# A change to a kernel

A Trainium2 kernel in raw Bass. Each change is traced through the code before it is run; then its result is given, and at the end why.

## The inputs

From the reference program:

~~~python
kernel_name = 'mk_adaln_attn_ffn_d2_seqx_r4_e9ee0b'
~~~

The reference program's inputs, by name, type and shape:

~~~text
x: float32 [32, 64, 256]
itok_B_0_7: int32 [32]
itok_B_0_2: int32 [32]
itok_B_0_8: int32 [32]
L0_cond_weight: float32 [8, 256, 256]
L0_cond_bias: float32 [8, 256]
L0_attn_wqkv: float32 [256, 3072]
L0_attn_wo: float32 [1024, 256]
L0_cond2_Wi0: float32 [5, 256, 1024]
L0_cond2_Wi1: float32 [5, 256, 1024]
L0_cond2_Wo: float32 [5, 1024, 256]
L0_cond2_sWi0: float32 [256, 1024]
L0_cond2_sWi1: float32 [256, 1024]
L0_cond2_sWo: float32 [1024, 256]
L0_cond2_g0: float32 [512, 256]
L0_cond2_g1: float32 [256, 2]
L0_ffn_router_weight: float32 [8, 256]
L0_ffn_router_bias: float32 [8]
L0_ffn_gate_up_proj: float32 [8, 1024, 256]
L0_ffn_gate_up_proj_bias: float32 [8, 1024]
L0_ffn_down_proj: float32 [8, 256, 512]
L0_ffn_down_proj_bias: float32 [8, 256]
L1_cond_wi: float32 [1024, 256]
L1_cond_wo: float32 [256, 1024]
L1_cond_common_wi_a: float32 [16, 256]
L1_cond_common_wi_b: float32 [1024, 16]
L1_cond_common_wo_a: float32 [16, 1024]
L1_cond_common_wo_b: float32 [256, 16]
L1_cond_experts_wi_a: float32 [8, 16, 256]
L1_cond_experts_wi_b: float32 [8, 1024, 16]
L1_cond_experts_wo_a: float32 [8, 16, 1024]
L1_cond_experts_wo_b: float32 [8, 256, 16]
L1_attn_W_attn: float32 [768, 256]
L1_attn_b_attn: float32 [768]
L1_attn_W_proj: float32 [256, 256]
L1_attn_b_proj: float32 [256]
L1_cond2_W1: float32 [10, 256, 64]
L1_cond2_b1: float32 [10, 64]
L1_cond2_W2: float32 [10, 64, 256]
L1_cond2_b2: float32 [10, 256]
L1_cond2_gamma: float32 [10, 256]
L1_cond2_beta: float32 [10, 256]
L1_ffn_W: float32 [256, 256]
L1_ffn_b: float32 [256]
L1_ffn_V_r: float32 [256, 32]
L1_ffn_C: float32 [256, 32]
~~~

## The kernel

This version passes the check below. Parts that the changes do not touch are left out, as marked.

~~~python
from contextlib import ExitStack
import numpy as np
import concourse.bass as bass
from concourse import mybir
F32 = mybir.dt.float32
F32R = mybir.dt.float32r
I32 = mybir.dt.int32
ALU = mybir.AluOpType
ACT = mybir.ActivationFunctionType
AX = mybir.AxisListType
P = 128
B, S, D = 32, 64, 256
N = B * S
KT = D // P
PAIRS = N // P
TB = 512
NTB = N // TB
HEADS = 16
HD0 = 64
HD1 = D // HEADS
QF = HEADS * HD0
# ... lines 22 to 25 left out
SLOTS = 4
BLOCKS = (B + E2 * (SLOTS - 1)) // SLOTS
EM, IM = 8, 512
# ... lines 29 to 35 left out
def bcast(ap, axis, n):
    ap = ap.unsqueeze(axis)
    shape = list(ap.shape)
    shape[axis] = n
    return ap.to_broadcast(shape)
def wait(eng, sem, value):
    if isinstance(value, int) and value <= 0:
        return
    eng.wait_ge(sem, value)
def live(p):
    return not isinstance(p, int) or 0 <= p < PAIRS
LEAD, TAIL = 3, 3
def pipeline(eng, step):
    for i in range(-2, LEAD):
        step(i, i % 2)
    trips = (PAIRS - 2 - LEAD) // 2
    with eng.Fori(0, trips) as t:
        for u in range(2):
            step(t * 2 + (LEAD + u), (LEAD + u) % 2)
    for i in range(LEAD + 2 * trips, PAIRS + TAIL):
        step(i, i % 2)
# ... lines 57 to 59 left out
        def sb(name, shape, dt=F32, c=ctx, side=None):
            return c.enter_context(nc.sbuf_tensor(name, shape, dt, side=side))
        def sem(name, kept=False):
            s = nc.alloc_semaphore(name=name)
            if not kept:
                used.append(s)
            return s
# ... lines 67 to 71 left out
        banks = [ctx.enter_context(nc.psum_tensor(f"bank{k}", [P, 512], F32)) for k in range(8)]
        xT = sb("xT", [P, KT, N + SLOTS * S])
        ident = sb("ident", [P, P])
        mask = sb("mask", [P, S])
# ... lines 76 to 107 left out
            zT = sb("zT", [P, KT, N], F32, c0, "right")
# ... lines 109 to 111 left out
        n_w, n_in = attention1_tensors(sb, sem, c1)
# ... lines 113 to 118 left out
    for dst, name, done in zip(w, ("c2_Wi0", "c2_Wi1", "c2_Wo"), sems):
        sp.dma_start(dst[:, :, :], io[name][bass.ds(e, 1), :, :].rearrange("e (k p) n -> p (e k) n", p=P)).then_inc(done, 16)
def attention0(nc, io, banks, sb0, sem, xT, ident, mask, cols, samp, samp_i, oh_sub, oh_lora, oh_lang,
               oh_lang10, slot_sample, block_expert, b_ws, b_w):
    with ExitStack() as c:
        def sb(name, shape, dt=F32):
            return sb0(name, shape, dt, c)
# ... lines 126 to 137 left out
        rc = [sb(f"rc{k}", [P, 512]) for k in range(2)]
        rs = [sb(f"rs{k}", [P, 512]) for k in range(2)]
        qk = [sb(f"qk{k}", [P, 2 * QF]) for k in range(2)]
        v = [sb(f"v{k}", [P, QF]) for k in range(2)]
        qT = sb("qT", [P, HEADS // 2, P])
        kpad = sb("kpad", [P, HEADS // 2, 2, P])
        sc = sb("sc", [P, HEADS, S])
        ex = sb("ex", [P, HEADS, S])
        mx = sb("mx", [P, HEADS])
        sm = sb("sm", [P, HEADS])
        ri = sb("ri", [P, HEADS])
        pr = sb("pr", [P, HEADS, P])
        prT = sb("prT", [P, HEADS, P])
        ctxT = sb("ctxT", [P, QF // P, P])
        same = ctxT[0:1, :, :].rearrange("p k n -> p (k n)").rearrange("p (a b) -> p a b", b=B)
# ... lines 153 to 186 left out
        with nc.Block() as block:
# ... lines 188 to 195 left out
                def step(i, par):
                    p = i + 2
                    if not live(p):
                        return
                    wait(sp, a_cond, p - 1)
                    for s in range(2):
                        e = sp.value_load(samp_i[0:1, 0, bass.ds(p * 2 + s, 1)], min_val=0, max_val=E0 - 1)
                        sp.dma_start(wsub[par][:, s, :, :], io["c0_wT"][bass.ds(e, 1), :, :].rearrange(
                            "e (k p) o -> p (e k) o", p=P)).then_inc(a_w[par], 16)
                    if isinstance(p, int) and p == 0:
                        for n in range(3):
                            sp.dma_start(w3[n], io["a0_wqkv"][:, n * QF:(n + 1) * QF].rearrange(
                                "(k p) n -> p k n", p=P)).then_inc(a_w3[n], 16)
                        sp.dma_start(wo[:, :, :], io["a0_wo"].rearrange("(k p) n -> p k n", p=P)).then_inc(a_wo, 16)
                        for n in rt:
                            sp.dma_start(rt[n][:], io["rt_" + n]).then_inc(a_route, 16)
# ... lines 212 to 223 left out
                def step(i, par):
                    if isinstance(i, int) and i == 0:
                        pool.wait_ge(a_whi, 3)
                        pool.tensor_tensor(w3_2[2][1][:, :, :], w3[2], w3_2[2][0][:, :, :].bitcast(F32),
                                           ALU.subtract).then_inc(a_wvlo, 1)
                    p = i + 2
                    if live(p):
                        wait(pool, a_cond, p - 1)
                        pool.tensor_copy(xs[par][:, :, :], xT[:, :, bass.ds(p * P, P)]).then_inc(a_xs, 1)
                    for half in range(2):
                        if live(i):
                            if half == 0:
                                wait(pool, a_tq_ready, 4 * (i - 2) + 4)
                            for c2 in range(2):
                                n = 4 * i + 2 * half + c2
                                wait(pool, a_rope, n + 1)
                                ch = 2 * half + c2
                                pool.tensor_tensor(qk[par][:, ch * 512:(ch + 1) * 512], rc[c2][:, :],
                                                   rs[c2][:, :], ALU.add).then_inc(a_add, 1)
                        if half == 0 and live(i - 2):
                            wait(pool, a_rec, i - 1)
                            if isinstance(i, int) and i == 2:
                                pool.wait_ge(a_zero, 3)
                            wait(pool, a_tp_ready, 4 * (i - 3) + 4)
                            if live(i):
                                pool.wait_ge(a_add, 4 * i + 2)
                            if live(i + 2):
                                pool.wait_ge(a_xs, i + 3)
                            pool.tensor_tensor(pr[0:S, :, 0:S], ex[0:S, :, :], bcast(ri[0:S, :], 2, S), ALU.mult).then_inc(a_p0, 1)
                            pool.wait_ge(a_p0, i - 1)
                            pool.tensor_tensor(pr[S:P, :, S:P], ex[S:P, :, :], bcast(ri[S:P, :], 2, S), ALU.mult).then_inc(a_p, 1)
                            pool.wait_ge(a_p, i - 1)
# ... lines 256 to 420 left out
            def _(dve):
# ... lines 422 to 456 left out
                    then(dve.tensor_tensor(hit[:, :, :], hit[:, :, :], rt["sm"][:, :, :], ALU.mult))
# ... lines 458 to 476 left out
                def step(i, par):
# ... lines 478 to 512 left out
                    if live(i - 1):
                        p = i - 1
                        wait(dve, a_exp, p)
                        for f in range(4):
                            dve.wait_ge(a_s_ready, 4 * p + f + 1)
                            for s in range(2):
                                rows = slice(S * s, S * s + S)
                                last = dve.tensor_tensor(
# ... lines 521 to 532 left out
    return t if isinstance(t, bass.AP) else t[tuple(slice(None) for _ in t.shape)]
# ... lines 534 to 537 left out
def gated_ffn(nc, io, banks, sb0, sem, xT, eo, sT, slot_sample, block_expert, ws, b_w, g_w, g_in):
    with ExitStack() as c:
        def sb(name, shape, dt=F32):
            return sb0(name, shape, dt, c)
        SW = SLOTS * S
# ... lines 543 to 558 left out
        def piece(t, q):
            w = t[q // 2]
            half = w.shape[1] // 2
            return w[:, (q % 2) * half:(q % 2 + 1) * half, :]
        with nc.Block() as block:
# ... lines 564 to 580 left out
            def _(pool):
                def gather(v):
                    for j in range(SLOTS):
                        s = pool.value_load(slot_sample[0:1, bass.ds(v * SLOTS + j, 1)], min_val=0, max_val=B + SLOTS - 1)
                        last = pool.tensor_copy(xg[:, :, j * S:(j + 1) * S], xT[:, :, bass.ds(s * S, S)])
# ... lines 586 to 698 left out
            def _(dve):
# ... lines 700 to 703 left out
                def scatter(u, par, j):
# ... lines 705 to 708 left out
                    for o in range(KT):
                        last = dve.tensor_copy(eo[:, o, bass.ds(s * S, S)], banks[4 + 2 * par + o][:, j * S:(j + 1) * S])
                    if j == SLOTS - 1:
                        last.then_inc(b_o, 1)
                def store(u, par, j):
# ... lines 714 to 716 left out
                    for o in range(KT):
                        last = dve.tensor_copy(sT[:, o, bass.ds((u - BLOCKS) * SW, SW)], banks[4 + 2 * par + o][:, 0:SW])
# ... lines 719 to 769 left out
def mix(nc, io, banks, sb0, sem, eo, sT, hh, hl, lgT, weights, g_w, g_in):
    ws, wh, wl, m_w, m_whi, m_wlo = weights
    with ExitStack() as c:
        def sb(name, shape, dt=F32):
            return sb0(name, shape, dt, c)
# ... lines 775 to 779 left out
        zs = sb("zs", [P, B])
# ... lines 781 to 794 left out
        with nc.Block() as block:
# ... lines 796 to 832 left out
            def _(act):
# ... lines 834 to 840 left out
                for t in range(NTB):
                    act.wait_ge(g_l, t + 1)
                    last = act.activation(lgT[:, t * TB:(t + 1) * TB], banks[2 + t][0:EM, :], ACT.Copy)
# ... lines 844 to 874 left out
def mixture(nc, io, banks, sb0, sem, hh, hl, lgT, ident, weights, acc):
    ws, wh, wl, m_w, m_whi, m_wlo = weights
    with ExitStack() as c:
        def sb(name, shape, dt=F32):
            return sb0(name, shape, dt, c)
# ... lines 880 to 900 left out
        def steps(two_experts, eng, peel=0):
            two_experts(0)
            with eng.Fori(1, EM // 2 - peel) as t:
                two_experts(t)
            for t in range(EM // 2 - peel, EM // 2):
                two_experts(t)
        def last(t, par):
            return isinstance(t, int) and t * 2 + par == EM - 1
        with nc.Block() as block:
# ... lines 910 to 917 left out
            def _(pe):
# ... lines 919 to 927 left out
                def bias(tb):
                    pe.wait_ge(m_ct, 2 if tb == 0 else PAIRS // 4)
                    wait(pe, m_b, 2 * (tb - 1))
                    for b in range(2):
                        for tt in range(2):
                            at = (4 * tb + 2 * b + tt) * P
# ... lines 934 to 945 left out
                def down(n, par, wpar, b):
                    pe.wait_ge(m_al, n * JT + JT)
                    wait(pe, m_d, 2 * (n - 2) + b + 1)
                    for tt in range(2):
                        at = (2 * b + tt) * P
# ... lines 951 to 988 left out
            def _(act):
# ... lines 990 to 994 left out
                def two_experts(t):
                    for par in range(2):
                        for tb in range(NTB):
                            n = (t * 2 + par) * NTB + tb
                            for j in range(JT):
# ... lines 1000 to 1008 left out
                                if isinstance(m, int) and 3 <= m < 3 + NTB:
                                    act.wait_ge(m_b_ready, m - 2)
                                    for b in range(2):
                                        at = 4 * (m - 3) + 2 * b
# ... lines 1013 to 1026 left out
            def _(dve):
# ... lines 1028 to 1070 left out
                def add_down(e, n, tb, b):
# ... lines 1072 to 1075 left out
                    for tt in range(2):
                        t = 4 * tb + 2 * b + tt
                        last = dve.scalar_tensor_tensor(
# ... lines 1079 to 1109 left out
def attention1_tensors(sb, sem, c):
    w = {n: sb("n_" + n, s, F32, c) for n, s in dict(
        wat=[P, KT, 3 * D], bv=[P, D], wp=[P, KT, D], bp=[P, KT],
        bat=[P, 4],
        fac=[P, 2, S],
        hm=[P, P // HD1]).items()}
    return w, sem("n_in")
# ... lines 1117 to 1123 left out
def lora_ffn(nc, io, banks, sb0, sem, xT, zT, acc, ident, oh_lora, n_w, n_in):
    with ExitStack() as c:
        def sb(name, shape, dt=F32):
            return sb0(name, shape, dt, c)
# ... lines 1128 to 1153 left out
        FW, FO = KT * 2, FT // 2
# ... lines 1155 to 1168 left out
        def steps(two, eng):
            two(0)
            with eng.Fori(1, NTB // 2) as t:
                two(t)
        def first(u):
            return isinstance(u, int) and u == 0
        with nc.Block() as block:
            @block.sync
            def _(sp):
                sp.dma_start(eia[:, :, :], io["l_eiaT"].rearrange("(k p) n -> p k n", p=P)).then_inc(l_e[0], 16)
                sp.dma_start(eib[:, :], io["l_eibT"]).then_inc(l_e[1], 16)
                for dst, name in ((cia, "l_cia"), (cib, "l_cibT"), (coa, "l_coa"), (cob, "l_cobT")):
                    sp.dma_start(dst[:, :], io[name]).then_inc(l_small, 16)
# ... lines 1182 to 1187 left out
            def _(pe):
# ... lines 1189 to 1197 left out
                for n in range(FW + FO):
# ... lines 1199 to 1204 left out
                    else:
                        for g in range(2):
                            at = (2 * (n - FW) + g) * P
                            mm = pe.matmul(banks[4 + n % 4][:, g * D:(g + 1) * D], coa[:, at:at + P], cob[:, :],
# ... lines 1209 to 1219 left out
                def up(u, f):
                    m = FT * u + f
                    if isinstance(m, int) and m < 2:
                        pe.wait_ge(l_lowl, m + 1)
                    wait(pe, l_hl, m - 1)
                    at = bass.ds(u * TB, TB)
                    for k in range(KT):
                        mm3(pe, banks[f % 2][:, :], [w[:, k, f * P:(f + 1) * P] for w in wi2],
                            [x[:, k, at] for x in x2], k == 0, False)
                    if f == 0 and isinstance(u, int):
                        pe.wait_ge(l_lowl, u + 1)
                    mm3(pe, banks[f % 2][:, :], [w[:, f * P:(f + 1) * P] for w in eib2], [x[:, at] for x in low2],
                        False, True).then_inc(l_h_ready, 1)
                def second(u, par, f):
                    pe.wait_ge(l_hl, FT * u + (f + 1))
                    if f == 0:
                        if isinstance(u, int) and u < 2:
# ... lines 1237 to 1265 left out
                steps(two, pe)
# ... lines 1267 to 1269 left out
            def _(pool):
                for n, (src, (hi, lo), _) in enumerate(pieces):
                    pool.wait_ge(l_wh, n + 1)
                    pool.tensor_tensor(whole(lo), src, whole(hi).bitcast(F32), ALU.subtract).then_inc(l_wl, 1)
            @block.scalar
            def _(act):
                def split(n):
# ... lines 1277 to 1281 left out
                    act.activation(whole(hi), src, ACT.Copy).then_inc(l_wh, 1)
                for n in range(XN):
# ... lines 1284 to 1286 left out
                    act.activation(x_piece(x2[0], n), x_piece(xT, n), ACT.Copy).then_inc(l_xh, 1)
                for n in range(2, 2 + FW + FO):
                    split(n)
                for t in range(NTB):
                    act.wait_ge(l_low, t + 1)
                    act.activation(low2[0][:, t * TB:(t + 1) * TB], low[t % 2][:, :], ACT.Copy).then_inc(l_lowh, 1)
                split(2 + FW + FO)
                split(3 + FW + FO)
                def lowo_hi(u):
                    act.wait_ge(l_lo, u + 1)
                    wait(act, l_o_ready, u)
                    act.activation(lowo2[0][:, :], low[0][:, :], ACT.Copy).then_inc(l_loh, 1)
# ... lines 1299 to 1306 left out
                steps(two, act)
                lowo_hi(NTB - 1)
            @block.vector
            def _(dve):
                def x_lo(n):
                    dve.wait_ge(l_xh, n + 1)
                    dve.tensor_tensor(x_piece(x2[1], n), x_piece(xT, n), x_piece(x2[0], n).bitcast(F32),
                                      ALU.subtract).then_inc(l_xl, 1)
                for n in range(XN):
                    dve.wait_ge(l_s_ready, n + 1)
                    at = x_piece(xT, n)
                    dve.tensor_tensor(at, banks[n % 4][:, :], at, ALU.add).then_inc(l_x, 1)
# ... lines 1319 to 1321 left out
                for n in range(FW + FO):
# ... lines 1323 to 1327 left out
                    at = fold((wi, wo), n)
# ... lines 1329 to 1331 left out
                    dve.scalar_tensor_tensor(at, bank, 2.0, at, ALU.mult, ALU.add).then_inc(l_f, 1)
                for t in range(NTB):
# ... lines 1334 to 1336 left out
                    dve.tensor_tensor(by(low[t % 2][:, :]), by(banks[t][:, :]),
                                      bcast(oh_lora[:, t * (TB // S):(t + 1) * (TB // S)], 2, S), ALU.mult).then_inc(l_low, 1)
                    dve.wait_ge(l_lowh, t + 1)
                    at = slice(t * TB, (t + 1) * TB)
                    dve.tensor_tensor(low2[1][:, at], low[t % 2][:, :], low2[0][:, at].bitcast(F32),
                                      ALU.subtract).then_inc(l_lowl, 1)
                def mask(u, par):
# ... lines 1344 to 1347 left out
                    dve.tensor_tensor(by(low[0][:, :]), by(banks[2 + par][:, :]),
                                      bcast(oh_lora[:, bass.ds(u * (TB // S), TB // S)], 2, S), ALU.mult).then_inc(l_lo, 1)
                def lowo_lo(u):
                    dve.wait_ge(l_loh, u + 1)
                    dve.tensor_tensor(lowo2[1][:, :], low[0][:, :], lowo2[0][:, :].bitcast(F32),
                                      ALU.subtract).then_inc(l_lol, 1)
                def store(u, par):
                    dve.wait_ge(l_o_ready, u + 1)
                    for o in range(KT):
                        last = dve.tensor_copy(zT[:, o, bass.ds(u * TB, TB)], banks[4 + 2 * par + o][:, :])
                    last.then_inc(l_o, 1)
                def two(t):
                    for par in range(2):
                        u = t * 2 + par
                        for f in range(FT):
                            if f == 1 and not first(u):
                                lowo_lo(u - 1)
                            dve.wait_ge(l_hh, FT * u + (f + 1))
                            dve.scalar_tensor_tensor(hid2[f % 2][1][:, :], banks[f % 2][:, :], 0.0,
                                                     hid2[f % 2][0][:, :].bitcast(F32), ALU.max, ALU.subtract).then_inc(l_hl, 1)
                            if f == 0 and not first(u):
                                mask(u - 1, 1 - par)
                            if f == 2 and not first(u):
                                store(u - 1, 1 - par)
                steps(two, dve)
                mask(NTB - 1, 1)
                lowo_lo(NTB - 1)
                store(NTB - 1, 1)
def attention1(nc, io, banks, sb0, sem, xT, zT, ident, mask, n_w, n_in, f_w, f_in):
# ... lines 1377 to 1563 stand in the diff
        wt=[P, KT, D], vr=[32, D], ct=[32, D], fb=[P, KT], ones=[P, P]).items()}
    return w, sem("f_in")
def load_adapter(sp, io, w, f_in):
    for n, name in (("b1", "f_b1"), ("vr", "f_vrT"), ("ct", "f_cT"), ("fb", "f_b"), ("ones", "f_ones")):
        sp.dma_start(w[n][:, :], io[name]).then_inc(f_in, 16)
    sp.dma_start(w["tab"][:, :, :], io["f_tab"]).then_inc(f_in, 16)
    for n, name in (("w1", "f_w1"), ("w2", "f_w2"), ("wt", "f_wT")):
        sp.dma_start(w[n][:, :, :], io[name].rearrange("(k p) n -> p k n", p=P)).then_inc(f_in, 16)
def adapter_ffn(nc, io, banks, sb0, sem, xT, oh_lang, oh_lang10, out, w, f_in):
    with ExitStack() as c:
        def sb(name, shape, dt=F32):
            return sb0(name, shape, dt, c)
        def halves(name, shape):
            return [sb(f"f_{name}_{part}", shape, F32R) for part in ("hi", "lo")]
        FB = 256
        NB = N // FB
        BS = FB // S
        b1, w2, tab, wt, vr, ct, fb, ones = (w[n] for n in ("b1", "w2", "tab", "wt", "vr", "ct", "fb", "ones"))
        ones_r = sb("f_ones_r", [P, P], F32R)
        w1_2, w2_2, wt_2 = (halves(n, list(w[n].shape)) for n in ("w1", "w2", "wt"))
        ps = sb("f_ps", [P, 3, KT, B])
        x2 = [halves(f"x{k}", [P, KT, FB]) for k in range(2)]
        h = [sb(f"f_h{k}", [P, FB]) for k in range(LT)]
# ... lines 1587 to 1603 left out
        def steps(eng, step):
            for i in range(4):
                step(i, i % 2)
            with eng.Fori(2, NB // 2) as t:
                for par in range(2):
                    step(t * 2 + par, par)
            for i in range(NB, NB + 3):
                step(i, i % 2)
        def on(i):
            return not isinstance(i, int) or 0 <= i < NB
        def tokens(i):
            return bass.ds(i * FB, FB)
        def by(ap):
            return ap.rearrange("p k (b n) -> p k b n", n=S)
        def of(what, i):
            return bcast(ps[:, what, :, bass.ds(i * BS, BS)], 3, S)
        def both(bank):
            return bank[:, :].rearrange("p (k n) -> p k n", k=KT)
        with nc.Block() as block:
            @block.sync
            def _(sp):
                def step(i, par):
                    if on(i - 3):
                        sp.wait_ge(f_o, i - 2)
                        sp.dma_start(out[:, tokens(i - 3)].rearrange("(k p) n -> p k n", p=P),
                                     xT[:, :, tokens(i - 3)]).then_inc(f_st, 16)
                steps(sp, step)
                sp.wait_ge(f_st, 16 * NB)
            @block.tensor
            def _(pe):
                pe.wait_ge(f_in, 144)
                for k in range(KT):
                    mm = pe.matmul(banks[7][:, k * D:(k + 1) * D], vr[:, k * P:(k + 1) * P], ct[:, :], start=True, stop=True)
                mm.then_inc(f_w_ready, 1)
                for what in range(3):
                    for k in range(KT):
                        at = (what * KT + k) * B
                        mm = pe.matmul(banks[6][:, at:at + B], tab[:, what, k * P:(k + 1) * P], oh_lang10[:, :],
# ... lines 1642 to 1657 left out
                def step(i, par):
                    if on(i):
                        if isinstance(i, int) and i == 0:
# ... lines 1661 to 1664 left out
                    if on(i - 1):
# ... lines 1666 to 1671 left out
                    if on(i - 3):
                        pe.wait_ge(f_nl, i - 2)
                        if isinstance(i, int) and i < 5:
# ... lines 1675 to 1682 left out
                    if on(i):
                        if isinstance(i, int) and i == 0:
# ... lines 1685 to 1687 left out
                    if on(i - 1):
# ... lines 1689 to 1692 left out
                    if on(i):
                        adapter(i, par, 1)
                steps(pe, step)
            @block.scalar
            def _(act):
                act.wait_ge(f_in, 144)
                def x_hi(i, par):
                    wait(act, f_a_ready, i - 1)
                    act.activation(x2[par][0][:, :, :], xT[:, :, tokens(i)], ACT.Copy).then_inc(f_xh, 1)
                x_hi(0, 0)
                act.activation(w1_2[0][:, :, :], w["w1"][:, :, :], ACT.Copy).then_inc(f_whi, 1)
                act.activation(w2_2[0][:, :, :], w2[:, :, :], ACT.Copy).then_inc(f_whi, 1)
                act.activation(ones_r[:, :], ones[:, :], ACT.Copy)
                act.wait_ge(f_w, 1)
                act.activation(wt_2[0][:, :, :], wt[:, :, :], ACT.Copy).then_inc(f_whi, 1)
# ... lines 1708 to 1711 left out
                def h_hi(i, j):
                    act.wait_ge(f_hm, LT * i + (j + 1))
                    act.activation(h2[j][0][:, :], h[j][:, :], ACT.Copy).then_inc(f_hh, 1)
                def step(i, par):
                    if on(i):
                        relu(i, 0, par)
                        relu(i, 1, par)
                        h_hi(i, 0)
                    if on(i - 1):
                        act.wait_ge(f_r, i)
                        wait(act, f_m_ready, i - 1)
                        act.activation(r2[0][:, :, :], r[1 - par][:, :, :], ACT.Copy).then_inc(f_rh, 1)
                    if on(i):
                        for j in range(2, LT):
                            relu(i, j, par)
                            h_hi(i, j - 1)
                    if on(i - 1):
                        act.wait_ge(f_c, i)
                        wait(act, f_v_ready, i - 1)
                        act.activation(sq[:, :, :], r[1 - par][:, :, :], ACT.Square).then_inc(f_sq, 1)
                    if on(i):
                        h_hi(i, LT - 1)
                        if on(i + 1):
                            x_hi(i + 1, 1 - par)
                    if on(i - 1):
                        act.wait_ge(f_var, i)
                        act.activation(sd[:, :], sd[:, :], ACT.Sqrt).then_inc(f_sd, 1)
                    if on(i - 2):
                        act.wait_ge(f_be, i - 1)
                        wait(act, f_o_ready, i - 2)
                        act.activation(n2[0][:, :, :], nm[par][:, :, :], ACT.Copy).then_inc(f_nh, 1)
                steps(act, step)
            @block.gpsimd
            def _(pool):
                def x_lo(i, par):
                    pool.wait_ge(f_xh, i + 1)
                    pool.tensor_tensor(x2[par][1][:, :, :], xT[:, :, tokens(i)], x2[par][0][:, :, :].bitcast(F32),
                                       ALU.subtract).then_inc(f_xl, 1)
                def mask(i, j):
                    pool.wait_ge(f_h, LT * i + (j + 1))
                    hj = h[j][:, :].rearrange("p (b n) -> p b n", n=S)
                    pool.tensor_tensor(hj, hj, bcast(oh_lang[:, j, bass.ds(i * BS, BS)], 2, S), ALU.mult).then_inc(f_hm, 1)
                def step(i, par):
                    if on(i):
                        for j in range(LT):
                            mask(i, j)
                    if on(i - 2):
                        at = by(nm[par][:, :, :])
                        pool.wait_ge(f_n, i - 1)
                        pool.tensor_tensor(at, at, of(1, i - 2), ALU.mult).then_inc(f_g, 1)
                        pool.wait_ge(f_g, i - 1)
                        pool.tensor_tensor(at, at, of(2, i - 2), ALU.add).then_inc(f_be, 1)
                    if on(i):
                        wait(pool, f_r, i)
                        if isinstance(i, int) and i == 0:
                            pool.wait_ge(f_t, 1)
                        pool.tensor_tensor(by(xb[:, :, :]), by(xT[:, :, tokens(i)]), of(0, i), ALU.add).then_inc(f_xb, 1)
                        if on(i + 1):
                            x_lo(i + 1, 1 - par)
# ... lines 1771 to 1773 left out
            def _(dve):
# ... lines 1775 to 1792 left out
                def step(i, par):
# ... lines 1794 to 1813 left out
                    if on(i - 1):
                        at = r[1 - par][:, :, :]
# ... lines 1816 to 1821 left out
                    if on(i - 3):
                        dve.wait_ge(f_o_ready, i - 2)
                        for k in range(KT):
                            at = xT[:, k, tokens(i - 3)]
                            last = dve.scalar_tensor_tensor(at, banks[7 - par][:, k * FB:(k + 1) * FB], fb[:, k:k + 1], at,
# ... lines 1827 to 1835 left out
def constants():
    f = np.float32
    pos = np.arange(S, dtype=f)
    half = HD0 // 2
# ... lines 1840 to 1915 left out
~~~

## The check

Each version is built for the chip and then run in the instruction-level simulator with its race detector on. The run must end, and the outputs must be finite and agree with the reference within bounds. A version can fail by a data race, a semaphore race, a deadlock, NaN or inf, wrong values, a read of memory that it has not written, or a refusal by the build. The simulator fills memory that was never written with NaN and refuses most reads of bytes that still belong to an earlier tile. The race detector takes semaphore waits and drains, with what follows from them, as order. Queue order serves between TensorE's matmuls and transposes, except in the row-tile case below; on another engine it does not order a compute instruction's write after an earlier compute instruction's read, whatever the distance. It also counts as data races, when nothing orders them, two engines on one PSUM bank and 32-partition quadrant, reads included; two matmuls from different row tiles of one tiling mode into one bank and quadrant; and two Pool instructions in which different Q7 cores both read or both write the same 16 partitions, the cores being counted from each operand's start partition. A wait on an engine's compute instruction covers its earlier compute instructions. Most reads of SBUF or PSUM bytes last written under another tensor's name are refused, padding included.

## Change 1, to the kernel above

~~~diff
--- before.py
+++ after.py
@@ -1377,187 +1377,225 @@
     with ExitStack() as c:
         def sb(name, shape, dt=F32):
             return sb0(name, shape, dt, c)
-        HT = P // HD1
+        HG = 4
+        VW = HD1 + 1
         wat, bat, bv, fac, hm, wp, bp = (n_w[n] for n in ("wat", "bat", "bv", "fac", "hm", "wp", "bp"))
-        zs = [sb(f"zs{k}", [P, KT, P]) for k in range(2)]
+        ident_r = sb("n_ident_r", [P, P], F32R)
+        mask_r = sb("n_mask_r", [P, 2 * HG, S], F32R)
+        hm4 = sb("n_hm4", [P, HG])
         qT = [sb(f"qT{k}", [P, 2, P]) for k in range(2)]
         kT = [sb(f"kT{k}", [P, 2, P]) for k in range(2)]
-        kpad = [sb(f"k1pad{k}", [P, 2, HT, P]) for k in range(2)]
-        v = [sb(f"vp{k}", [P, HEADS, 32]) for k in range(2)]
-        sc = sb("sc1", [P, HEADS, S])
-        ex = [sb(f"ex1_{k}", [P, HEADS, S]) for k in range(2)]
-        mx = sb("mx1", [P, HEADS])
-        sm = sb("sm1", [P, HEADS])
-        ri = sb("ri1", [P, HEADS])
-        pr = [sb(f"pr1_{k}", [P, HEADS, P]) for k in range(2)]
-        prT = sb("prT1", [P, HEADS, P])
-        ctxT = sb("ctxT1", [P, 2, P])
-        n_zero, n_zs, n_qk_ready, n_qk, n_kp, n_v_ready, n_v = (sem(n) for n in (
-            "n_zeroed", "n_z_staged", "n_qk_ready", "n_qk_scaled", "n_k_spread", "n_v_ready", "n_v_copied"))
-        n_s_ready, n_s, n_mx, n_sub, n_exp, n_sum, n_rec, n_p0, n_p, n_tp_ready, n_tp, n_c_ready, n_c, n_o_ready, n_o = (
-            sem(n) for n in ("n_s_ready", "n_s_masked", "n_max", "n_subtracted", "n_exp", "n_sum", "n_recip", "n_probs_half", "n_probs",
-                             "n_trp_ready", "n_trp_copied", "n_ctx_ready", "n_ctx_copied", "n_out_ready", "n_out_added"))
+        kpad = [sb(f"k1pad{k}", [P, 2, HG, P]) for k in range(2)]
+        vb = [sb(f"vb{k}", [P, 2, HEADS // 2, 2, VW]) for k in range(2)]
+        sc = sb("sc1", [P, 2, 512])
+        ex = sb("ex1", [P, 2, 512])
+        mx = sb("mx1", [P, 2, HEADS // 2])
+        rc = sb("rec1", [P, HEADS])
+        prT = sb("prT1", [P, 2, 4, P])
+        cx = sb("cx1", [P, HEADS, HD1])
+        ctxT = sb("ctxT1", [P, KT, P])
+        n_zero, n_const, n_hm, n_qk_ready, n_qk, n_kp, n_v_ready, n_v = (sem(n) for n in (
+            "n_zeroed", "n_mask_rounded", "n_head_mask", "n_qk_ready", "n_qk_scaled", "n_k_spread", "n_v_ready", "n_v_copied"))
+        n_s_ready, n_mx, n_s, n_exp, n_tp_ready, n_tp, n_c_ready, n_rec, n_c, n_ct_ready, n_ct, n_o_ready, n_o = (
+            sem(n) for n in ("n_s_ready", "n_max", "n_subtracted", "n_exp", "n_trp_ready", "n_trp_copied", "n_ctx_ready",
+                             "n_recip", "n_ctx_normed", "n_trc_ready", "n_trc_copied", "n_out_ready", "n_out_added"))
+        def on(p):
+            return 0 <= p < PAIRS
+        def steps(step):
+            for i in range(-2, PAIRS + 1):
+                step(i)
+        def half(s):
+            return slice(S * s, S * s + S)
         with nc.Block() as block:
             @block.sync
             def _(sp):
                 load_adapter(sp, io, f_w, f_in)
             @block.gpsimd
             def _(pool):
-                for t in v + pr:
-                    pool.memset(t[:, :, :], 0.0).then_inc(n_zero, 1)
+                for t in vb:
+                    pool.memset(t[:, :, :, :, :], 0.0).then_inc(n_zero, 1)
+                pool.wait_ge(n_zero, 2)
+                for n, t in enumerate(vb):
+                    for k in range(2):
+                        pool.memset(t[half(k), :, :, k, HD1:VW], 1.0).then_inc(n_zero, 1)
+                        pool.wait_ge(n_zero, 2 * n + k + 3)
                 pool.wait_ge(n_in, 112)
-                def step(i, par):
-                    if live(i - 2):
-                        if isinstance(i, int) and i == 2:
-                            pool.wait_ge(n_zero, 4)
-                        wait(pool, n_tp_ready, 4 * (i - 3) + 4)
-                        if live(i - 1):
-                            pool.wait_ge(n_kp, i)
-                        pool.wait_ge(n_rec, i - 1)
-                        pool.tensor_tensor(pr[par][0:S, :, 0:S], ex[par][0:S, :, :], bcast(ri[0:S, :], 2, S),
-                                           ALU.mult).then_inc(n_p0, 1)
-                        pool.wait_ge(n_p0, i - 1)
-                        pool.tensor_tensor(pr[par][S:P, :, S:P], ex[par][S:P, :, :], bcast(ri[S:P, :], 2, S),
-                                           ALU.mult).then_inc(n_p, 1)
-                        pool.wait_ge(n_p, i - 1)
-                    if live(i):
-                        wait(pool, n_s_ready, 4 * (i - 1))
-                        pool.wait_ge(n_qk, i + 1)
+                pool.tensor_tensor(hm4[:, :], hm[:, 0:HG], hm[:, HG:2 * HG], ALU.add).then_inc(n_hm, 1)
+                pool.wait_ge(n_hm, 1)
+                def step(i):
+                    p = i + 2
+                    if on(p):
+                        pool.wait_ge(n_qk, p + 1)
+                        wait(pool, n_s_ready, 2 * (p - 1))
                         for t in range(2):
-                            last = pool.tensor_tensor(kpad[par][:, t, :, :], bcast(kT[par][:, t, :], 1, HT),
-                                                      bcast(hm[:, :], 2, P), ALU.mult)
+                            last = pool.tensor_tensor(kpad[p % 2][:, t, :, :], bcast(kT[p % 2][:, t, :], 1, HG),
+                                                      bcast(hm4[:, :], 2, P), ALU.mult)
                         last.then_inc(n_kp, 1)
-                pipeline(pool, step)
+                steps(step)
             @block.tensor
             def _(pe):
                 pe.wait_ge(n_in, 112)
-                def step(i, par):
-                    if live(i - 1):
-                        p = i - 1
-                        pe.wait_ge(n_kp, p + 1)
-                        for f in range(4):
-                            if f == 2:
-                                wait(pe, n_v, i - 1)
-                                for k in range(KT):
-                                    mm = pe.matmul(banks[2][:, 0:D], zs[1 - par][:, k, :], wat[:, k, 2 * D:3 * D], start=k == 0,
-                                                   stop=k == KT - 1)
-                                mm.then_inc(n_v_ready, 1)
-                            wait(pe, n_s, 4 * p + f - 1)
-                            pe.matmul(banks[4 + f % 2][:, :], qT[1 - par][:, f // 2, :],
-                                      kpad[1 - par][:, f // 2, 4 * (f % 2):4 * (f % 2) + 4, :], start=True, stop=True).then_inc(n_s_ready, 1)
-                    if live(i - 3):
-                        p = i - 3
-                        pe.wait_ge(n_c, p + 1)
-                        wait(pe, n_o, p)
-                        for o in range(KT):
-                            for k in range(KT):
-                                mm = pe.matmul(banks[0][:, o * P:(o + 1) * P], wp[:, k, o * P:(o + 1) * P], ctxT[:, k, :],
-                                               start=k == 0, stop=k == KT - 1)
-                        mm.then_inc(n_o_ready, 1)
-                    if live(i + 1):
-                        pe.wait_ge(n_zs, i + 2)
-                        wait(pe, n_qk, i + 1)
-                        for t in range(4):
-                            for k in range(KT):
-                                mm = pe.matmul(banks[1][:, t * P:(t + 1) * P], wat[:, k, t * P:(t + 1) * P], zs[1 - par][:, k, :],
-                                               start=k == 0, stop=k == KT - 1)
+                def scores(p):
+                    pe.wait_ge(n_kp, p + 1)
+                    if p == 0:
+                        pe.wait_ge(n_const, 2)
+                    for j in range(2):
+                        wait(pe, n_s, 2 * (p - 1) + j + 1)
+                        pe.matmul(banks[2 + j][:, :], ident_r[:, :], mask_r[:, :, :], start=True, stop=False)
+                    for t in range(2):
+                        for s in range(2):
+                            for j in range(2):
+                                mm = pe.matmul(banks[2 + j][half(s), t * 256:(t + 1) * 256], qT[p % 2][half(j), t, half(s)],
+                                               kpad[p % 2][half(j), t, :, half(s)], start=False, stop=t == 1)
+                                if t == 1 and s == 1:
+                                    mm.then_inc(n_s_ready, 1)
+                def values(p):
+                    wait(pe, n_v, p)
+                    for s in range(2):
+                        for k in range(KT):
+                            for h in range(2):
+                                w = wat[:, k, 2 * D:3 * D].rearrange("p (g h d) -> p g h d", h=2, d=HD1)[:, :, h, :]
+                                mm = pe.matmul(banks[0][half(h), s * P:(s + 1) * P],
+                                               zT[:, k, p * P + S * s:p * P + S * s + S], w, start=k == 0, stop=k == KT - 1)
+                    mm.then_inc(n_v_ready, 1)
+                def qk(p, t0):
+                    if t0 == 0:
+                        wait(pe, n_qk, p)
+                        wait(pe, n_ct, p - 2)
+                    for t in range(t0, t0 + 2):
+                        for k in range(KT):
+                            mm = pe.matmul(banks[1][:, t * P:(t + 1) * P], wat[:, k, t * P:(t + 1) * P],
+                                           zT[:, k, p * P:(p + 1) * P], start=k == 0, stop=k == KT - 1)
+                    if t0 == 2:
                         mm.then_inc(n_qk_ready, 1)
-                    if live(i - 2):
-                        p = i - 2
-                        pe.wait_ge(n_p, p + 1)
-                        for f in range(4):
-                            wait(pe, n_tp, 4 * p + f - 1)
-                            for j in range(4):
-                                mm = pe.transpose(banks[6 + f % 2][:, j * P:(j + 1) * P], pr[par][:, 4 * f + j, :], ident[:, :])
-                            mm.then_inc(n_tp_ready, 1)
-                    if live(i - 2):
-                        p = i - 2
-                        pe.wait_ge(n_tp, 4 * p + 4)
-                        for t in range(2):
-                            for q in range(4):
-                                for s in range(2):
-                                    h = 8 * t + 2 * q + s
-                                    mm = pe.matmul(banks[3][32 * q:32 * q + 32, t * P:(t + 1) * P], v[par][:, h, :],
-                                                   prT[:, h, :], start=s == 0, stop=s == 1)
+                def probs_transposed(p, j):
+                    pe.wait_ge(n_exp, 2 * p + j + 1)
+                    wait(pe, n_tp, 2 * (p - 1) + j + 1)
+                    for m in range(4):
+                        mm = pe.transpose(banks[4 + j][:, m * P:(m + 1) * P], ex[:, j, m * P:(m + 1) * P], ident[:, :])
+                    mm.then_inc(n_tp_ready, 1)
+                def context(p, j):
+                    pe.wait_ge(n_tp, 2 * p + j + 1)
+                    if j == 0:
+                        pe.wait_ge(n_v, p + 1)
+                        wait(pe, n_c, p)
+                    for m in range(4):
+                        g = 4 * (m // 2) + 2 * j + m % 2
+                        for s in range(2):
+                            mm = pe.matmul(banks[6][half(s), g * 2 * VW:(g + 1) * 2 * VW], prT[:, j, m, half(s)],
+                                           vb[p % 2][:, s, g, :, :], start=True, stop=True)
+                    if j == 1:
                         mm.then_inc(n_c_ready, 1)
-                pipeline(pe, step)
+                def context_transposed(p):
+                    pe.wait_ge(n_c, p + 1)
+                    wait(pe, n_qk, min(p + 3, PAIRS))
+                    for k in range(KT):
+                        mm = pe.transpose(banks[1][:, k * P:(k + 1) * P], cx[:, 8 * k:8 * k + 8, :], ident[:, :])
+                    mm.then_inc(n_ct_ready, 1)
+                def project(p):
+                    pe.wait_ge(n_ct, p + 1)
+                    wait(pe, n_o, p)
+                    for o in range(KT):
+                        for k in range(KT):
+                            mm = pe.matmul(banks[7][:, o * P:(o + 1) * P], wp[:, k, o * P:(o + 1) * P], ctxT[:, k, :],
+                                           start=k == 0, stop=k == KT - 1)
+                    mm.then_inc(n_o_ready, 1)
+                def step(i):
+                    if on(i):
+                        scores(i)
+                    if on(i - 1):
+                        context_transposed(i - 1)
+                    if on(i):
+                        values(i)
+                    if on(i + 2):
+                        qk(i + 2, 0)
+                    if on(i):
+                        probs_transposed(i, 0)
+                    if on(i + 2):
+                        qk(i + 2, 2)
+                    if on(i - 1):
+                        project(i - 1)
+                    if on(i):
+                        probs_transposed(i, 1)
+                        for j in range(2):
+                            context(i, j)
+                steps(step)
             @block.scalar
             def _(act):
-                def step(i, par):
-                    if live(i + 1):
-                        wait(act, n_v_ready, i)
-                        act.activation(zs[1 - par][:, :, :], zT[:, :, bass.ds((i + 1) * P, P)], ACT.Copy).then_inc(n_zs, 1)
-                    if live(i - 2):
-                        p = i - 2
-                        for f in range(4):
-                            act.wait_ge(n_tp_ready, 4 * p + f + 1)
-                            act.activation(prT[:, 4 * f:4 * f + 4, :], banks[6 + f % 2][:, :].rearrange(
-                                "p (t n) -> p t n", n=P), ACT.Copy).then_inc(n_tp, 1)
-                    if live(i - 1):
-                        act.wait_ge(n_sub, i)
-                        wait(act, n_p, i - 2)
-                        act.activation(ex[1 - par][:, :, :], sc[:, :, :], ACT.Exp).then_inc(n_exp, 1)
-                    if live(i - 2):
-                        act.wait_ge(n_c_ready, i - 1)
-                        act.activation(ctxT[:, :, :], banks[3][:, 0:2 * P].rearrange("p (t n) -> p t n", n=P),
-                                       ACT.Copy).then_inc(n_c, 1)
-                pipeline(act, step)
+                act.activation(ident_r[:, :], ident[:, :], ACT.Copy).then_inc(n_const, 1)
+                act.activation(mask_r[:, :, :], bcast(mask[:, :], 1, 2 * HG), ACT.Copy).then_inc(n_const, 1)
+                def step(i):
+                    if on(i - 1):
+                        p = i - 1
+                        act.wait_ge(n_ct_ready, p + 1)
+                        wait(act, n_o_ready, p)
+                        act.activation(ctxT[:, :, :], banks[1][:, 0:D].rearrange("p (k n) -> p k n", k=KT),
+                                       ACT.Copy).then_inc(n_ct, 1)
+                    if on(i):
+                        for j in range(2):
+                            act.wait_ge(n_s, 2 * i + j + 1)
+                            wait(act, n_tp_ready, 2 * (i - 1) + j + 1)
+                            act.activation(ex[:, j, :], sc[:, j, :], ACT.Exp).then_inc(n_exp, 1)
+                            act.wait_ge(n_tp_ready, 2 * i + j + 1)
+                            wait(act, n_c_ready, i)
+                            act.activation(prT[:, j, :, :], banks[4 + j][:, :].rearrange("p (m n) -> p m n", n=P),
+                                           ACT.Copy).then_inc(n_tp, 1)
+                steps(step)
             @block.vector
             def _(dve):
                 dve.wait_ge(n_in, 112)
-                def step(i, par):
-                    if live(i - 2):
-                        p = i - 2
-                        dve.wait_ge(n_exp, p + 1)
-                        wait(dve, n_p, p)
-                        dve.tensor_reduce(sm[:, :], ex[par][:, :, :], AX.X, ALU.add).then_inc(n_sum, 1)
-                        dve.wait_ge(n_sum, p + 1)
-                        dve.reciprocal(ri[:, :], sm[:, :]).then_inc(n_rec, 1)
-                    if live(i - 1):
-                        p = i - 1
-                        wait(dve, n_exp, p)
-                        for f in range(4):
-                            dve.wait_ge(n_s_ready, 4 * p + f + 1)
-                            for s in range(2):
-                                rows = slice(S * s, S * s + S)
-                                last = dve.tensor_tensor(
-                                    sc[rows, 4 * f:4 * f + 4, :],
-                                    banks[4 + f % 2][rows, :].rearrange("p (h n) -> p h n", n=P)[:, :, S * s:S * s + S],
-                                    bcast(mask[rows, :], 1, 4), ALU.add)
-                            last.then_inc(n_s, 1)
-                        dve.wait_ge(n_s, 4 * p + 4)
-                        dve.tensor_reduce(mx[:, :], sc[:, :, :], AX.X, ALU.max).then_inc(n_mx, 1)
-                        dve.wait_ge(n_mx, p + 1)
-                        dve.tensor_tensor(sc[:, :, :], sc[:, :, :], bcast(mx[:, :], 2, S), ALU.subtract).then_inc(n_sub, 1)
-                    if live(i - 1):
-                        dve.wait_ge(n_v_ready, i)
-                        if isinstance(i, int) and i == 1:
-                            dve.wait_ge(n_zero, 2)
-                        for s in range(2):
-                            vv = v[1 - par][:, s:HEADS:2, HD1 * s:HD1 * s + HD1]
+                def softmax(p, j):
+                    dve.wait_ge(n_s_ready, 2 * p + j + 1)
+                    at = banks[2 + j][:, :].rearrange("p (h n) -> p h n", n=S)
+                    dve.tensor_reduce(mx[:, j, :], at, AX.X, ALU.max).then_inc(n_mx, 1)
+                    dve.wait_ge(n_mx, 2 * p + j + 1)
+                    wait(dve, n_exp, 2 * (p - 1) + j + 1)
+                    dve.tensor_tensor(sc[:, j, :].rearrange("p (h n) -> p h n", n=S), at, bcast(mx[:, j, :], 2, S),
+                                      ALU.subtract).then_inc(n_s, 1)
+                def normalise(p):
+                    dve.wait_ge(n_c_ready, p + 1)
+                    at = banks[6][:, 0:HEADS * VW].rearrange("p (h d) -> p h d", d=VW)
+                    dve.reciprocal(rc[:, :], at[:, :, HD1:VW].rearrange("p h d -> p (h d)")).then_inc(n_rec, 1)
+                    dve.wait_ge(n_rec, p + 1)
+                    wait(dve, n_ct_ready, p)
+                    dve.tensor_tensor(cx[:, :, :], at[:, :, 0:HD1], bcast(rc[:, :], 2, HD1), ALU.mult).then_inc(n_c, 1)
+                def step(i):
+                    if on(i - 1):
+                        normalise(i - 1)
+                    if on(i):
+                        for j in range(2):
+                            softmax(i, j)
+                        dve.wait_ge(n_v_ready, i + 1)
+                        wait(dve, n_c_ready, i - 1)
+                        if i == 0:
+                            dve.wait_ge(n_zero, 6)
+                        for h in range(2):
                             last = dve.tensor_tensor(
-                                vv, banks[2][:, 0:D].rearrange("p (h s d) -> p h s d", s=2, d=HD1)[:, :, s, :],
-                                bv[:, :].rearrange("p (h s d) -> p h s d", s=2, d=HD1)[:, :, s, :], ALU.add)
+                                vb[i % 2][half(h), :, :, h, 0:HD1],
+                                banks[0][half(h), 0:D].rearrange("p (s g d) -> p s g d", s=2, d=HD1),
+                                bcast(bv[half(h), :].rearrange("p (g h d) -> p g h d", h=2, d=HD1)[:, :, h, :], 1, 2), ALU.add)
                         last.then_inc(n_v, 1)
-                    if live(i - 3):
-                        p = i - 3
-                        dve.wait_ge(n_o_ready, p + 1)
-                        for o in range(KT):
-                            at = xT[:, o, bass.ds(p * P, P)]
-                            last = dve.scalar_tensor_tensor(at, banks[0][:, o * P:(o + 1) * P], bp[:, o:o + 1], at,
-                                                            ALU.add, ALU.add)
-                        last.then_inc(n_o, 1)
-                    if live(i + 1):
-                        dve.wait_ge(n_qk_ready, i + 2)
-                        wait(dve, n_kp, i)
+                    if on(i + 2):
+                        p = i + 2
+                        dve.wait_ge(n_qk_ready, p + 1)
+                        wait(dve, n_s_ready, 2 * (p - 1))
+                        wait(dve, n_kp, p - 1)
                         for t in range(4):
-                            dst = (qT[1 - par] if t < 2 else kT[1 - par])[:, t % 2, :]
+                            dst = (qT if t < 2 else kT)[p % 2][:, t % 2, :]
                             last = dve.scalar_tensor_tensor(
                                 dst.rearrange("p (s n) -> p s n", s=2),
                                 banks[1][:, t * P:(t + 1) * P].rearrange("p (s n) -> p s n", s=2), bat[:, t:t + 1],
                                 bcast(fac[:, t // 2, :], 1, 2), ALU.add, ALU.mult)
                         last.then_inc(n_qk, 1)
-                pipeline(dve, step)
+                    if on(i - 1):
+                        p = i - 1
+                        dve.wait_ge(n_o_ready, p + 1)
+                        for o in range(KT):
+                            at = xT[:, o, p * P:(p + 1) * P]
+                            last = dve.scalar_tensor_tensor(at, banks[7][:, o * P:(o + 1) * P], bp[:, o:o + 1], at,
+                                                            ALU.add, ALU.add)
+                        last.then_inc(n_o, 1)
+                steps(step)
 def adapter_tensors(sb, sem, c):
     w = {n: sb("f_" + n, s, F32, c) for n, s in dict(
         w1=[P, KT, LANG * A2], b1=[P, LT], w2=[P, LT, D], tab=[LANG, 3, D],
~~~

### Trace

1. The diff, in order:
 - Tensors: `zs`, `v`, `pr`, `sm`, `ri` go. `ident_r` and `mask_r` (F32R), `hm4`, `vb` [P,2,8,2,17], `rc` and `cx` come. `kpad` falls from 8 to 4 head slots, `sc` and `ex` become [P,2,512].
 - Semaphores: a new set; the `Fori` pipeline becomes static `steps`, i from -2 to 16.
 - Pool: zeroes `vb`, writes ones columns, builds `hm4`, spreads K.
 - PE: mask through identity into banks 2 and 3, scores in 64-row tiles, values in bank 0, q/k in bank 1, probability transposes in banks 4 and 5, context in bank 6, its transpose in bank 1, projection in bank 7.
 - ACT: rounds constants, exp, copies `prT` and `ctxT`.
 - DVE: max and subtract from PSUM, normalise after context, values plus bias, q/k scaling, residual.

2. Head arithmetic. `hm4` = `hm[:, 0:HG] + hm[:, HG:2*HG]` marks partitions whose 16-row group is g mod 4. Scores use `qT[..][half(j), t, half(s)]` (K=64, M=64) with `kpad[..][half(j), t, :, half(s)]` (N=256). Bank 2+j, column (t,g4,n), is head 8t+4j+g4. The transpose of block m holds local heads 2m and 2m+1, which are heads 8(m//2)+4j+2(m%2)+u. Their pair is 4(m//2)+2j+m%2, exactly the line for `g`. The heads agree.

3. Values. `banks[0][half(h), s*P:(s+1)*P]` gets tokens of sample s and heads 2g+h. DVE adds bias into `vb[half(h), :, :, h, 0:HD1]`, shape [64,2,8,16] on all operands. Rows of half h hold only block h, the other block stays zero, so 128 contraction rows give two separate heads. Column 16 is one on the same blocks, hence the exp sum. Bank 6 uses 8·34 = 272 columns; `HEADS * VW` = 272. All are written on both partition halves before `normalise`.

4. Written bits. The mask matmul has `start=True` over a whole bank on four quadrants; later ones are `start=False` and add. The t=0 columns never receive `stop=True`. The Trainium skill's PSUM page says the last flag has no observable effect. Values: group s=1 starts after s=0 has closed both k, so clearing bits harms nothing. Context groups are single matmuls. Projection closes each o before the next.

5. Row tiles. Could two row tiles meet in one bank and quadrant? j=0 uses rows 0-63 and bank 2, j=1 uses rows 64-127 and bank 3. The mask matmul is a full-array tile, a different mode. Column tiles s share a bank on disjoint partitions. Closed. `n_s_ready` rises at t=1, s=1 for j=0 and then j=1; the skill's TensorE page states that matmuls complete in program order, packed tiles included, so value 2p+1 is j=0.

6. Pool start. Two full memsets bring `n_zero` to 2, waited. The half memsets starting at partition 64 use other cores than the full ones did; each is followed by `wait_ge(n_zero, 2*n+k+3)`: 3, 4, 5, 6. No unordered overlap remains. `n_in` 112 is seven loads of 16. `hm4` is waited by `n_hm`. DVE waits `n_zero` 6 at i=0.

7. K spread. Pair p waits `n_qk >= p+1` and `n_s_ready >= 2(p-1)`, so scores p-2 have finished with that `kpad`. For p=2 this is 2, both increments of scores 0. DVE writing `qT`/`kT` of p waits 2(p-1) and `n_kp >= p-1`; both readers of p-2 are covered. `scores` waits `n_kp >= p+1`, which carries `n_qk`.

8. Bank 1, the shared one. PE step i: `context_transposed(i-1)` waits `n_qk >= min(i+2,16)`, so DVE has read pair i+1. Then `qk(i+2, 0)` waits `n_ct >= i`, so ACT has read the transposes. Step 1: `n_qk` 3, then `n_ct` 1. Step 7: 9, then 7. Step 15: 16. Step 16: 16. DVE reads bank 1 only after `n_qk_ready`, behind that ACT read. No collision between the readers.

9. Could the cycle lock? PE step i waits `n_c >= i`; DVE's `normalise(i-1)` is first in its step and needs `n_c_ready >= i` from PE step i-1 and `n_ct_ready >= i-1`, also earlier. `n_qk >= i+2` comes from DVE step i-1. DVE then does both softmaxes, waits values i (PE issues them before q/k), then `n_qk_ready >= i+3`. That second q/k half stands after `probs_transposed(i,0)`, needing exp (i,0), which needs `n_s` 2i+1, done. `project(i-1)` waits `n_ct >= i`, the first act of ACT step i, and `n_o >= i-1` from DVE step i-1. ACT's exp (i,1) follows the `prT` copy (i,0), which needs a transpose PE has issued. `context(i,0)` needs `n_v >= i+1`, which DVE gives before its q/k wait. No cycle. In steps -2 and -1 only q/k work exists.

10. Same-engine reuse. `mx[:, j]` is rewritten at p while its reader was the subtract of p-1: `softmax` first waits `n_s_ready`, and PE waited `n_s >= 2(p-1)+j+1` before those scores. `rc`: `normalise(p)` waits `n_c_ready >= p+1`, and context p waited `n_c >= p`. `sc` waits `n_exp`; `cx` waits `n_ct_ready >= p`; `vb[i%2]` waits `n_c_ready >= i-1`, context i-2. On ACT, `ex` waits `n_tp_ready` 2(i-1)+j+1, `prT` waits `n_c_ready >= i`, `ctxT` waits `n_o_ready >= p`. All closed.

11. PSUM readers: banks 2/3 against `n_s`, 4/5 against `n_tp`, 6 against `n_c`, 0 against `n_v >= p`, 7 against `n_o >= p`. Each covers the last reader before PE rewrites.

12. Operand legality. Each DVE op has at most one PSUM tensor input; halves at 64 match in all operands. The bias add has three free dims, as has the adapter's `of` multiply. Pool touches SBUF only. F32R operands are written as F32R by ACT and guarded by `n_const` 2. Two forms stay open: `at[:, :, HD1:VW].rearrange("p h d -> p (h d)")` merges a size-1 dim after stride 17, which is one stride in fact; and the transpose input `cx[:, 8*k:8*k+8, :]` is contiguous 8x16 = 128. Both are expressible; whether the builder accepts them is not shown.

13. Numbers. The mask passes through 0·mask products: an infinite mask would give NaN. Its values are in left-out lines. A finite large negative value masks as before, and rounding it to F32R changes nothing. Each row's sum is at least one, so the reciprocal is safe. Dividing after context equals dividing before. Space falls: `pr`, `kpad`, `ex` shrink by far more than `vb`, `mask_r`, `cx` add.

14. Weighing: no ordering, bank or index fault was found. The riskiest access is bank 1 shared by q/k and context transposes; `wait(pe, n_ct, p - 2)` and `wait(pe, n_qk, min(p + 3, PAIRS))` close it. What remains is builder acceptance of two views and the unseen mask value. The forecast is a pass.

Verdict before the run: it passes the check (chance of passing: 80 in 100).

### Result

The version passed the check. It also gave the right result on a Trainium2 chip.

## Why change 1 passed

A near version failed with a data race:

~~~text
RaceCondition: Serialization hazard (Pool instruction with Q7 core 0 writing SBUF partitions 64-79 then Pool instruction with Q7 core 4 writing SBUF partitions 64-79): the earlier instruction is Pool instruction #418 and engine Pool is only synchronized with Pool instructions through #414 when the current instruction issues; two Q7 cores both reading, or both writing, the same 16 SBUF partitions at the same time can corrupt data and hang the Pool engine (seen on trn2 hardware). Make the Pool engine wait for the earlier instruction's completion before it issues the current one.
Earlier instruction:
[cut]
~~~

From that version to this one:

~~~diff
--- before.py
+++ after.py
@@ -1416,7 +1416,8 @@
                     pool.memset(t[:, :, :, :, :], 0.0).then_inc(n_zero, 1)
                 pool.wait_ge(n_zero, 2)
-                for t in vb:
+                for n, t in enumerate(vb):
                     for k in range(2):
                         pool.memset(t[half(k), :, :, k, HD1:VW], 1.0).then_inc(n_zero, 1)
+                        pool.wait_ge(n_zero, 2 * n + k + 3)
                 pool.wait_ge(n_in, 112)
                 pool.tensor_tensor(hm4[:, :], hm[:, 0:HG], hm[:, HG:2 * HG], ALU.add).then_inc(n_hm, 1)
~~~

The place most easily broken is the start of the Pool block. Cores are counted from the operand's start partition (a settled rule, shown by the message). `pool.memset(t[half(k), :, :, k, HD1:VW], 1.0)` with k=1 starts at partition 64, so core 0 writes 64-79. The add that writes `hm4[:, :]` starts at 0, so core 4 writes 64-79.

The near version had no wait on those memsets: after `pool.wait_ge(n_zero, 2)` only the `n_in` wait preceded the add. The message says core 0 and then core 4 write 64-79, with Pool synchronized only through #414 while the earlier instruction is #418. After a k=1 memset, the add is the only Pool instruction that starts at partition 0, reaches 64-79 and waits for none of the ones memsets: the K spread stands behind `n_hm`. So the later party is the `hm4` add, and the earlier one is a k=1 memset. The four ones memsets come after the full ones, as #415 to #418 come after #414, which points to the last of them.

Here `pool.wait_ge(n_zero, 2 * n + k + 3)` asks for 3, 4, 5 and 6. The last value is met only when all four ones memsets are complete, so the add issues after them. By the core rule the half memsets do not conflict with each other: k=0 uses cores 0-3 on 0-63, k=1 uses cores 0-3 on 64-127. The wait for 6 alone would therefore cover the add (not run). The full memsets are covered by the wait for 2, and the add itself by `pool.wait_ge(n_hm, 1)` before the K spread.

The trace in hindsight. The forecast was right. Step 6 decided it: it noted that memsets starting at partition 64 use other cores than full ones, and counted the waits 3, 4, 5, 6. It did not name the `hm4` add, the likely later party in the near version's race, and step 14 ranked bank 1 as riskiest instead.

The result settles step 12's doubts: the builder accepts the merged size-1 dim and the `cx` transpose input. It also settles step 13's worry about an infinite mask giving NaN. That step's claim that F32R rounding of the mask "changes nothing" rested on left-out values, as did step 6's "seven loads".

To carry over. When Pool instructions start at partition 64 next to ones that start at 0, count the Q7 cores from each operand's start and look for a completion wait before the next Pool instruction that touches the same partitions, even if it writes a different tensor.
